# A change to a kernel

A Trainium2 kernel in raw Bass. Each change is traced through the code before it is run; then its result is given, and at the end why.

## The inputs

The reference program's inputs, by name, type and shape:

~~~text
x: float32 [32, 128, 128]
itok_B_0_2: int32 [32]
itok_B_0_7: int32 [32]
L0_cond_w1_nr: float32 [128, 128]
L0_cond_b1_nr: float32 [128]
L0_cond_w2_nr: float32 [128, 128]
L0_cond_b2_nr: float32 [128]
L0_cond_w1_tsr: float32 [128, 128]
L0_cond_b1_tsr: float32 [128]
L0_cond_w2_tsr: float32 [128, 128]
L0_cond_b2_tsr: float32 [128]
L0_cond_w1_sr: float32 [128, 256]
L0_cond_b1_sr: float32 [256]
L0_cond_w2_sr: float32 [256, 128]
L0_cond_b2_sr: float32 [128]
L0_cond_w3_sr: float32 [128, 128]
L0_cond_b3_sr: float32 [128]
L0_cond_gamma: float32 [128]
L0_cond_beta: float32 [128]
L1_cond_Wi: float32 [8, 128, 512]
L1_cond_bi: float32 [8, 512]
L1_cond_Wo: float32 [8, 512, 128]
L1_cond_bo: float32 [8, 128]
L1_cond_gamma: float32 [8, 128]
L1_cond_beta: float32 [8, 128]
~~~

## The kernel

This version passes the check below.

~~~python
from contextlib import ExitStack
import concourse.bass as bass
from concourse import mybir
P = 128
G = 4
ALU = mybir.AluOpType
ACT = mybir.ActivationFunctionType
F32 = mybir.dt.float32
F32R = mybir.dt.float32r
I32 = mybir.dt.int32
EPS0 = 1e-5
EPS1 = 1e-12
def conditional_then_expert_layers(nc, x, indices, w0, rows0, cols0_dram, wi, wo, b_hid_dram, rows1, out):
    N, S, H = x.shape
    _, E, I = wi.shape
    NG = N // G
    KI = I // P
    BR = 4
    NR, TSR, SR = range(3)
    AHEAD = 3
    assert S == P and H == P and I == 4 * P and NG % 2 == 0 and NG >= 6
    assert w0.shape == (H, 9 * H) and rows0.shape == (5 * H,) and rows1.shape == (3 * E * H,)
    with ExitStack() as ctx:
        def sb(name, shape, dt=F32):
            return ctx.enter_context(nc.sbuf_tensor(name, shape, dt))
        def psum(name, shape):
            return ctx.enter_context(nc.psum_tensor(name, shape, F32))
        def sem(name):
            return ctx.enter_context(nc.semaphore(name))
        ident = sb("ident", [P, P])
        raw_idx = sb("raw_idx", [P, 2, N], I32)
        idx_tmp = sb("idx_tmp", [1, 2, N], I32)
        is_sr = sb("is_sr", [P, N + G], I32)
        sr_mask = sb("sr_mask", [P, G], I32)
        branch = sb("branch", [1, N + 2 * G], I32)
        expert_of = sb("expert_of", [1, N], I32)
        x_in = sb("x_in", [P, 2, G, H])
        tok = sb("tok", [P, N, H])
        n_tok = sb("n_tok", [P, 2, G, H])
        x1T = sb("x1T", [P, N, S])
        w_in = sb("w_in", [P, 4, H])
        w_first = sb("w_first", [P, 2, G, H])
        w_last = sb("w_last", [P, BR, H])
        w_mid = sb("w_mid", [P, 2, H])
        gb0_row = sb("gb0_row", [P, 2, H])
        cols0 = sb("cols0", [P, 7])
        SR_HI, MID, GAMMA, BETA = range(3, 7)
        b_last = sb("b_last", [P, BR, H])
        wi_sb = sb("wi_sb", [P, E, I])
        wo_sb = sb("wo_sb", [P, E, KI, H])
        b_hid = sb("b_hid", [P, E, KI])
        w_hid = sb("w_hid", [P, 4, I])
        bo_row = sb("bo_row", [P, E, H])
        g1_row = sb("g1_row", [P, E, H])
        be1_row = sb("be1_row", [P, E, H])
        xT = sb("xT", [P, G, S])
        h_lo = sb("h_lo", [P, 2, G, S])
        h_hi = sb("h_hi", [P, G, S])
        h_sr = sb("h_sr", [P, G, S])
        hidT = sb("hidT", [P, 2, KI, S])
        stats0 = sb("stats0", [P, G, 6])
        mv0 = sb("mv0", [P, 2, G, 2])
        var0 = sb("var0", [P, 2, G])
        rstd0 = sb("rstd0", [P, 2, G])
        stats1 = sb("stats1", [P, 2, 6])
        mv1 = sb("mv1", [P, 2, 2, 2])
        var1 = sb("var1", [P, 2, 2])
        rstd1 = sb("rstd1", [P, 2, 2])
        eps0 = sb("eps0", [P, G])
        eps1 = sb("eps1", [P, 2])
        gelu_fetched = sb("gelu_fetched", [P, 1])
        minus_half = sb("minus_half", [P, G])
        p_xT = psum("p_xT", [P, G, S])
        p_hT = [psum(f"p_hT{k}", [P, G, S]) for k in range(2)]
        p_mid = psum("p_mid", [P, G, S])
        p_last = psum("p_last", [P, G, H])
        p_x1T = psum("p_x1T", [P, G, S])
        p_hid = [psum(f"p_hid{k}", [P, I]) for k in range(2)]
        p_out = (p_mid, p_xT)
        idx_loaded = sem("idx_loaded")
        x_loaded = [sem(f"x_loaded{k}") for k in range(2)]
        tok_start_loaded = sem("tok_start_loaded")
        tok_rest_loaded = sem("tok_rest_loaded")
        w_in_loaded = sem("w_in_loaded")
        cols0_loaded = sem("cols0_loaded")
        b_last_loaded = sem("b_last_loaded")
        b_hid_loaded = sem("b_hid_loaded")
        w0_loaded = sem("w0_loaded")
        wi_loaded = sem("wi_loaded")
        wo_loaded = sem("wo_loaded")
        bo_loaded = sem("bo_loaded")
        rows_loaded = sem("rows_loaded")
        zeroed = sem("zeroed")
        ident_made = sem("ident_made")
        idx_step = sem("idx_step")
        idx_ready = sem("idx_ready")
        psum_cleared = sem("psum_cleared")
        xT_done = sem("xT_done")
        xT_copied = sem("xT_copied")
        w_first_ready = sem("w_first_ready")
        lo_done = sem("lo_done")
        hi_done = sem("hi_done")
        h_ready = sem("h_ready")
        mid_done = sem("mid_done")
        sr_ready = sem("sr_ready")
        mask_ready = sem("mask_ready")
        selected = sem("selected")
        last_done = sem("last_done")
        xb_ready = sem("xb_ready")
        y_ready = sem("y_ready")
        stats0_ready = sem("stats0_ready")
        mv0_ready = sem("mv0_ready")
        var0_ready = sem("var0_ready")
        rstd0_ready = sem("rstd0_ready")
        n_ready = sem("n_ready")
        residual_ready = sem("residual_ready")
        x1T_done = sem("x1T_done")
        x1T_copied = sem("x1T_copied")
        p_x1T_free = sem("p_x1T_free")
        bo_ready = sem("bo_ready")
        biased = sem("biased")
        w_hid_ready = sem("w_hid_ready")
        hid_done = sem("hid_done")
        hidT_ready = sem("hidT_ready")
        o_done = sem("o_done")
        r_ready = sem("r_ready")
        stats1_ready = sem("stats1_ready")
        mv1_ready = sem("mv1_ready")
        var1_ready = sem("var1_ready")
        rstd1_ready = sem("rstd1_ready")
        centred = sem("centred")
        y1_ready = sem("y1_ready")
        stored = sem("stored")
        sp_passed = sem("sp_passed")
        dve_passed = sem("dve_passed")
        x_dram = x.rearrange("(g j) s h -> g s j h", j=G)
        out_dram = out.rearrange("(g j) s h -> g s j h", j=G)
        def wait_alone(eng, s, value, passed):
            eng.wait_ge(s, value)
            eng.sem_inc(passed, 1)
        def group(t, g):
            return t[:, bass.ds(g * G, G), :]
        registers = {}
        def load_values(eng, name, src, first, count, top):
            for k in range(count):
                if f"{name}{k}" not in registers:
                    registers[f"{name}{k}"] = eng.alloc_register(f"{name}{k}")
            regs = [registers[f"{name}{k}"] for k in range(count)]
            eng.load(regs, src[0:1, bass.ds(first, count)])
            return regs, lambda k: eng.snap(regs[k], min_val=0, max_val=top)
        block = ctx.enter_context(nc.Block())
        def row(ap, first, n, parts=P):
            return ap[first:first + n].rearrange("(a n) -> a n", a=1).broadcast_to([parts, n])
        def flat(t):
            return t.rearrange("p a h -> p (a h)")
        W0 = 3 * 16
        ROWS = 2 * 16
        ZEROED = 6
        FIRST, LAST = 3, NG - 2
        @block.sync
        def _(sp):
            def load_x(g, par):
                if g > 1:
                    sp.wait_ge(xT_done, g - 1)
                sp.dma_start(x_in[:, par], x_dram[g]).then_inc(x_loaded[par], 16)
            def token_major(first, count):
                return x[first * G:(first + count) * G].rearrange("n s h -> s n h")
            load_x(0, 0)
            sp.dma_start(flat(w_in[:]), w0[:, 0:4 * H]).then_inc(w_in_loaded, 16)
            load_x(1, 1)
            sp.dma_start(flat(w_mid[:]), w0[:, 7 * H:9 * H]).then_inc(w0_loaded, 16)
            sp.dma_start(flat(b_last[:, 0:3, :]), row(rows0, 0, 3 * H)).then_inc(b_last_loaded, 16)
            sp.dma_start(flat(w_last[:, 0:3, :]), w0[:, 4 * H:7 * H]).then_inc(w0_loaded, 16)
            sp.dma_start(tok[:, 0:2 * G, :], token_major(0, 2)).then_inc(tok_start_loaded, 16)
            sp.dma_start(flat(gb0_row[:]), row(rows0, 3 * H, 2 * H)).then_inc(w0_loaded, 16)
            sp.dma_start(b_hid[:], b_hid_dram).then_inc(b_hid_loaded, 16)
            load_x(2, 0)
            load_x(3, 1)
            sp.dma_start(tok[:, 2 * G:N, :], token_major(2, NG - 2)).then_inc(tok_rest_loaded, 16)
            sp.dma_start(flat(bo_row[:]), row(rows1, 0, E * H)).then_inc(bo_loaded, 16)
            load_x(4, 0)
            load_x(5, 1)
            sp.dma_start(wi_sb[:], wi).then_inc(wi_loaded, 16)
            for g in range(6, NG):
                load_x(g, g % 2)
            sp.dma_start(wo_sb[:], wo).then_inc(wo_loaded, 16)
            for k, t in enumerate((g1_row, be1_row)):
                sp.dma_start(flat(t[:]), row(rows1, (k + 1) * E * H, E * H)).then_inc(rows_loaded, 16)
            with sp.Fori(0, NG - 1) as g:
                wait_alone(sp, y1_ready, g * G + G, sp_passed)
                sp.dma_start(out_dram[bass.ds(g, 1)].rearrange("a s j h -> (a s) j h"),
                             group(tok, g)).then_inc(stored, 16)
            for first in (N - G, N - G + 2):
                sp.wait_ge(y1_ready, first + 2)
                sp.dma_start(out[first:first + 2].rearrange("n s h -> s n h"), tok[:, first:first + 2, :]).then_inc(stored, 16)
            sp.wait_ge(stored, 16 * (NG + 1))
        @block.gpsimd
        def _(pool):
            nc.gpsimd.memset(ident[:], 0.0).then_inc(zeroed, 1)
            pool.wait_ge(zeroed, 1)
            nc.gpsimd.affine_select(out=ident[:], in_=ident[:], compare_op=ALU.not_equal, fill=1.0, base=0,
                                    pattern=[[-1, P]], channel_multiplier=1).then_inc(ident_made, 1)
            nc.gpsimd.memset(b_last[:, 3, :], 0.0).then_inc(zeroed, 1)
            nc.gpsimd.memset(w_last[:, 3, :], 0.0).then_inc(zeroed, 1)
            nc.gpsimd.memset(minus_half[:], -0.5).then_inc(zeroed, 1)
            nc.gpsimd.memset(eps0[:], EPS0).then_inc(zeroed, 1)
            nc.gpsimd.memset(eps1[:], EPS1).then_inc(zeroed, 1)
            pool.wait_ge(zeroed, ZEROED)
            def add_last_bias(g):
                _, br = load_values(pool, "pool_br", branch, g * G, G, BR - 1)
                for j in range(G):
                    at = tok[:, bass.ds(g * G + j, 1), :]
                    nc.gpsimd.tensor_tensor(out=at, in0=at, in1=b_last[:, bass.ds(br(j), 1), :], op=ALU.add).then_inc(xb_ready, 1)
            def invert_deviation0(g, par):
                pool.wait_ge(mv0_ready, g * G + G)
                nc.gpsimd.tensor_tensor(out=var0[:, par, :], in0=mv0[:, par, :, 1], in1=eps0[:], op=ALU.add).then_inc(var0_ready, 1)
                pool.wait_ge(var0_ready, g + 1)
                nc.gpsimd.tensor_tensor(out=rstd0[:, par, :], in0=var0[:, par, :], in1=minus_half[:], op=ALU.pow).then_inc(rstd0_ready, 1)
            def residual(g, par):
                pool.wait_ge(n_ready, g * G + G)
                nc.gpsimd.tensor_tensor(out=group(tok, g), in0=n_tok[:, par],
                                        in1=gb0_row[:, 0:1, :].broadcast_to([P, G, H]), op=ALU.mult).then_inc(residual_ready, 1)
            def add_bo(i, e):
                nc.gpsimd.tensor_tensor(out=tok[:, bass.ds(i, 1), :], in0=tok[:, bass.ds(i, 1), :],
                                        in1=bo_row[:, bass.ds(e, 1), :], op=ALU.add).then_inc(biased, 1)
            def invert_deviation1(u, par):
                if not isinstance(u, int) or u > 1:
                    pool.wait_ge(y1_ready, 2 * u - 2)
                pool.wait_ge(mv1_ready, 2 * u + 2)
                nc.gpsimd.tensor_tensor(out=var1[:, par, :], in0=mv1[:, par, :, 1], in1=eps1[:], op=ALU.add).then_inc(var1_ready, 1)
                pool.wait_ge(var1_ready, u + 1)
                nc.gpsimd.tensor_tensor(out=rstd1[:, par, :], in0=var1[:, par, :], in1=minus_half[:, 0:2], op=ALU.pow).then_inc(rstd1_ready, 1)
            def step(g, par):
                if not isinstance(g, int) or g < NG - 1:
                    add_last_bias(g + 1)
                invert_deviation0(g, par)
                residual(g - 1, 1 - par)
            pool.wait_ge(idx_ready, 1)
            pool.wait_ge(b_last_loaded, 16)
            pool.wait_ge(tok_start_loaded, 16)
            add_last_bias(0)
            add_last_bias(1)
            pool.wait_ge(tok_rest_loaded, 16)
            invert_deviation0(0, 0)
            pool.wait_ge(w0_loaded, W0)
            step(1, 1)
            pool.wait_ge(bo_loaded, 16)
            nc.gpsimd.tensor_tensor(out=bo_row[:], in0=bo_row[:], in1=gb0_row[:, 1:2, :].broadcast_to([P, E, H]),
                                    op=ALU.add).then_inc(bo_ready, 1)
            step(2, 0)
            with pool.Fori(FIRST, LAST, 2) as g:
                step(g, 1)
                step(g + 1, 0)
            pool.wait_ge(residual_ready, 2)
            pool.wait_ge(bo_ready, 1)
            def group_step(q, first=False):
                _, ex = load_values(pool, "pool_ex", expert_of, q * G, G, E - 1)
                for j in range(G):
                    add_bo(q * G + j, ex(j))
                    if j % 2 == 1 and not first:
                        invert_deviation1(2 * q - 4 + j // 2, j // 2)
            group_step(0, True)
            step(NG - 1, 1)
            residual(NG - 1, 1)
            group_step(1, True)
            group_step(2)
            pool.wait_ge(residual_ready, NG)
            with pool.Fori(3, NG) as q:
                group_step(q)
            for u in range(2 * NG - 4, 2 * NG):
                invert_deviation1(u, u % 2)
        @block.tensor
        def _(pe):
            def transpose_x(g, par):
                pe.wait_ge(x_loaded[par], 8 * (g - par) + 16)
                for j in range(G):
                    mm = nc.tensor.transpose(p_xT[:, j, :], x_in[:, par, j, :], ident[:])
                mm.then_inc(xT_done, 1)
            def transpose_n(g, par):
                pe.wait_ge(n_ready, g * G + G)
                pe.wait_ge(p_x1T_free, g + 1)
                for j in range(G):
                    mm = nc.tensor.transpose(p_x1T[:, j, :], n_tok[:, par, j, :], ident[:])
                mm.then_inc(x1T_done, 1)
            def load_branches(g, par):
                return load_values(pe, f"pe_br{par}_", branch, g * G, G, BR - 1)
            def first_product(g, par, after_mid=True):
                pe.wait_ge(w_first_ready, g * G + G)
                if not isinstance(g, int) or g > 0:
                    pe.wait_ge(h_ready, (G + 1) * g)
                pe.wait_ge(xT_copied, g + 1)
                for j in range(G):
                    mm = nc.tensor.matmul(p_hT[0][:, j, :], w_first[:, par, j, :], xT[:, j, :], start=True, stop=True)
                    if j == 0 and after_mid:
                        mm.then_inc(mid_done, 1)
                mm.then_inc(lo_done, 1)
                nc.tensor.matmul(flat(p_hT[1][:]), w_in[:, 3, :], flat(xT[:]), start=True, stop=True).then_inc(hi_done, 1)
            def mid_product(g, par, c):
                for j in range(G):
                    with pe.If_eq(c[j], SR):
                        pe.wait_ge(h_ready, (G + 1) * (g + 1))
                        nc.tensor.matmul(p_mid[:, j, :], w_mid[:, 0, :], h_lo[:, par, j, :], start=True, stop=False)
                        nc.tensor.matmul(p_mid[:, j, :], w_mid[:, 1, :], h_hi[:, j, :], start=False, stop=True)
            def last_product(g, par, c):
                pe.wait_ge(selected, g + 1)
                if not isinstance(g, int) or g > 0:
                    pe.wait_ge(y_ready, g)
                for j in range(G):
                    slot = bass.ds(pe.snap(c[j], min_val=0, max_val=BR - 1), 1)
                    mm = nc.tensor.matmul(p_last[:, j, :], h_lo[:, par, j, :], flat(w_last[:, slot, :]), start=True, stop=True)
                mm.then_inc(last_done, 1)
            def step(g, par, transpose_back=True):
                before = branches[1 - par]
                mid_product(g - 1, 1 - par, before)
                first_product(g, par)
                if not isinstance(g, int) or g < NG - 1:
                    transpose_x(g + 1, 1 - par)
                load_branches(g, par)
                last_product(g - 1, 1 - par, before)
                if transpose_back:
                    transpose_n(g - 3, 1 - par)
            def keep_warm(count):
                for _ in range(count):
                    nc.tensor.transpose(p_x1T[:, 0, :], ident[:], ident[:])
            pe.wait_ge(ident_made, 1)
            keep_warm(9)
            transpose_x(0, 0)
            keep_warm(7)
            pe.wait_ge(w_in_loaded, 16)
            first_product(0, 0, after_mid=False)
            transpose_x(1, 1)
            pe.wait_ge(idx_ready, 1)
            branches = [load_branches(g, g)[0] for g in range(2)]
            pe.wait_ge(w0_loaded, W0)
            pe.wait_ge(psum_cleared, 1)
            pe.wait_ge(zeroed, ZEROED)
            step(1, 1, False)
            step(2, 0, False)
            with pe.Fori(FIRST, LAST, 2) as g:
                step(g, 1)
                step(g + 1, 0)
            step(NG - 1, 1)
            def hidden(i, slot, par, after_mid=False):
                pe.wait_ge(w_hid_ready, i + 1)
                for k in range(KI):
                    cols = slice(k * P, (k + 1) * P)
                    mm = nc.tensor.matmul(p_hid[par][:, cols], w_hid[:, slot, cols], flat(x1T[:, bass.ds(i, 1), :]),
                                          start=True, stop=True)
                    if k == 0 and after_mid:
                        mm.then_inc(mid_done, 1)
                mm.then_inc(hid_done, 1)
            def output(i, j, e):
                for k in range(KI):
                    if k % 2 == 0:
                        pe.wait_ge(hidT_ready, KI * i + k + 2)
                    mm = nc.tensor.matmul(p_out[j // 2][:, j % 2, :], hidT[:, j % 2, k, :],
                                          wo_sb[:, bass.ds(e, 1), k, :].rearrange("p a h -> p (a h)"),
                                          start=(k == 0), stop=(k == KI - 1))
                mm.then_inc(o_done, 1)
            mid_product(NG - 1, 1, branches[1])
            hidden(0, 0, 0, after_mid=True)
            hidden(1, 1, 1)
            last_product(NG - 1, 1, branches[1])
            _, e0 = load_values(pe, "pe_e0_", expert_of, 0, G - 1, E - 1)
            pe.wait_ge(wo_loaded, 16)
            def group_step(q, first=False, last=False):
                for j in range(G):
                    i = q * G + j
                    if j == G - 1 and not last:
                        pe.wait_ge(x1T_copied, q + 2)
                    if j < G - 1 + (not last) and not (first and j == 0):
                        hidden(i + 1, (j + 1) % 4, (j + 1) % 2)
                    if first and j != 1:
                        g = NG - 3 + (j + 1) // 2
                        transpose_n(g, g % 2)
                    if j % 2 == 0 and not first:
                        pe.wait_ge(r_ready, 2 * q + j // 2 - 1)
                    if j == G - 1:
                        load_values(pe, "pe_ex", expert_of, i, 1 if last else G, E - 1)
                    output(i, j, e0(j) if first and j < G - 1 else pe.snap(registers[f"pe_ex{(j + 1) % G}"], min_val=0, max_val=E - 1))
            group_step(0, first=True)
            with pe.Fori(1, NG - 1) as q:
                group_step(q)
            group_step(NG - 1, last=True)
        @block.scalar
        def _(act):
            act.dma_start(flat(raw_idx[:]), indices.rearrange("(a b) n -> a (b n)", a=1).broadcast_to([P, 2 * N])).then_inc(idx_loaded, 16)
            act.dma_start(cols0[:], cols0_dram).then_inc(cols0_loaded, 16)
            act.wait_ge(zeroed, ZEROED)
            nc.scalar.activation(gelu_fetched[:], eps0[:, 0:1], ACT.Gelu)
            def copy_xT(g):
                act.wait_ge(xT_done, g + 1)
                nc.scalar.copy(xT[:], p_xT[:]).then_inc(xT_copied, 1)
            def gelu_in(g, par):
                _, br = load_values(act, "act_br", branch, g * G, G, BR - 1)
                act.wait_ge(lo_done, g + 1)
                for j in range(G):
                    nc.scalar.activation(h_lo[:, par, j:j + 1, :], p_hT[0][:, j:j + 1, :], ACT.Gelu,
                                         bias=cols0[:, bass.ds(br(j), 1)]).then_inc(h_ready, 1)
                act.wait_ge(hi_done, g + 1)
                nc.scalar.activation(h_hi[:], p_hT[1][:], ACT.Gelu, bias=cols0[:, SR_HI:SR_HI + 1]).then_inc(h_ready, 1)
            def gelu_mid(g):
                act.wait_ge(mid_done, g + 1)
                nc.scalar.activation(h_sr[:], p_mid[:], ACT.Gelu, bias=cols0[:, MID:MID + 1]).then_inc(sr_ready, 1)
            def copy_x1T(g):
                act.wait_ge(x1T_done, g + 1)
                nc.scalar.activation(group(x1T, g), p_x1T[:], ACT.Identity, bias=cols0[:, BETA:BETA + 1],
                                     scale=cols0[:, GAMMA:GAMMA + 1]).then_inc(x1T_copied, 1)
                act.wait_ge(x1T_copied, g + 1)
                act.sem_inc(p_x1T_free, 1)
            def step(g, par, transpose_back=True):
                gelu_mid(g - 1)
                gelu_in(g, par)
                copy_xT(g + 1)
                if transpose_back:
                    copy_x1T(g - 3)
            act.sem_inc(p_x1T_free, 1)
            copy_xT(0)
            act.wait_ge(idx_ready, 1)
            act.wait_ge(cols0_loaded, 16)
            gelu_in(0, 0)
            copy_xT(1)
            step(1, 1, False)
            step(2, 0, False)
            with act.Fori(FIRST, LAST, 2) as g:
                step(g, 1)
                step(g + 1, 0)
            _, ex = load_values(act, "act_e0_", expert_of, 0, G, E - 1)
            def place_w_hid(i):
                nc.scalar.copy(w_hid[:, i:i + 1, :], wi_sb[:, bass.ds(ex(i), 1), :]).then_inc(w_hid_ready, 1)
            gelu_mid(NG - 2)
            gelu_in(NG - 1, 1)
            act.wait_ge(wi_loaded, 16)
            place_w_hid(0)
            place_w_hid(1)
            copy_x1T(NG - 4)
            gelu_mid(NG - 1)
            place_w_hid(2)
            place_w_hid(3)
            act.wait_ge(b_hid_loaded, 16)
            def gelu_hidden(i, par, e):
                act.wait_ge(hid_done, i + 1)
                for k in range(KI):
                    nc.scalar.activation(hidT[:, par, k, :], p_hid[par][:, k * P:(k + 1) * P], ACT.Gelu,
                                         bias=b_hid[:, bass.ds(e, 1), k]).then_inc(hidT_ready, 1)
            def group_step(q, first=False):
                _, ex = load_values(act, "act_ex", expert_of, q * G, G, E - 1)
                for j in range(G):
                    gelu_hidden(q * G + j, j % 2, ex(j))
                    if first and j != 1:
                        copy_x1T(NG - 3 + (j + 1) // 2)
            group_step(0, first=True)
            with act.Fori(1, NG) as q:
                group_step(q)
        @block.vector
        def _(dve):
            dve.wait_ge(idx_loaded, 16)
            nc.vector.tensor_scalar(idx_tmp[:, 0, :], raw_idx[0:1, 0, :], 0, 8, ALU.is_lt, ALU.mult).then_inc(idx_step, 1)
            nc.vector.tensor_scalar(idx_tmp[:, 1, :], raw_idx[0:1, 1, :], 0, E, ALU.is_lt, ALU.mult).then_inc(idx_step, 1)
            nc.vector.tensor_scalar(branch[:, 0:N], raw_idx[0:1, 0, :], 0, 3, ALU.max, ALU.min).then_inc(idx_step, 1)
            dve.wait_ge(idx_step, 3)
            nc.vector.tensor_tensor(branch[:, 0:N], branch[:, 0:N], idx_tmp[:, 0, :], ALU.add).then_inc(idx_step, 1)
            nc.vector.tensor_tensor(expert_of[:], raw_idx[0:1, 1, :], idx_tmp[:, 1, :], ALU.add).then_inc(idx_step, 1)
            nc.vector.memset(branch[:, N:N + 2 * G], 0).then_inc(idx_step, 1)
            dve.wait_ge(idx_step, 6)
            nc.vector.tensor_scalar(branch[:, 0:N], branch[:, 0:N], 3, None, ALU.min).then_inc(idx_step, 1)
            nc.vector.tensor_scalar(expert_of[:], expert_of[:], 0, E - 1, ALU.max, ALU.min).then_inc(idx_step, 1)
            dve.wait_ge(idx_step, 8)
            nc.vector.nop().then_inc(idx_ready, 1)
            def place_w_first(g, par):
                _, br = load_values(dve, "dve_br", branch, g * G, G, BR - 1)
                if not isinstance(g, int) or g > 1:
                    dve.wait_ge(lo_done, g - 1)
                for j in range(G):
                    nc.vector.tensor_copy(w_first[:, par, j:j + 1, :], w_in[:, bass.ds(br(j), 1), :]).then_inc(w_first_ready, 1)
            dve.wait_ge(w_in_loaded, 16)
            place_w_first(0, 0)
            nc.vector.memset(p_mid[:], 0.0).then_inc(psum_cleared, 1)
            place_w_first(1, 1)
            nc.vector.tensor_scalar(is_sr[:, 0:N], raw_idx[:, 0, :], SR, None, ALU.is_equal).then_inc(idx_step, 1)
            nc.vector.memset(is_sr[:, N:N + G], 0).then_inc(idx_step, 1)
            dve.wait_ge(idx_step, 10)
            def select(g, par):
                wait_alone(dve, sr_ready, g + 1, dve_passed)
                nc.vector.copy_predicated(h_lo[:, par], sr_mask[:, :, None].broadcast_to([P, G, S]), h_sr[:]).then_inc(selected, 1)
            def set_mask(g):
                if not isinstance(g, int) or g > 0:
                    dve.wait_ge(selected, g)
                nc.vector.tensor_copy(sr_mask[:], is_sr[:, bass.ds(g * G, G)]).then_inc(mask_ready, 1)
            def norm0(g, par, reuse=True):
                dve.wait_ge(rstd0_ready, g + 1)
                if reuse:
                    dve.wait_ge(x1T_done, g - 1)
                    dve.wait_ge(residual_ready, g - 1)
                for j in range(G):
                    nc.vector.tensor_scalar(n_tok[:, par, j:j + 1, :], tok[:, bass.ds(g * G + j, 1), :],
                                            mv0[:, par, j, 0:1], rstd0[:, par, j:j + 1],
                                            ALU.subtract, ALU.mult).then_inc(n_ready, 1)
            def step(g, par):
                dve.wait_ge(last_done, g + 1)
                dve.wait_ge(xb_ready, g * G + G)
                nc.vector.tensor_tensor(group(tok, g), p_last[:], group(tok, g), ALU.add).then_inc(y_ready, 1)
                wait_alone(dve, y_ready, g + 1, dve_passed)
                for j in range(G):
                    nc.vector.bn_stats(stats0[:, j, :], flat(tok[:, bass.ds(g * G + j, 1), :])).then_inc(stats0_ready, 1)
                if not isinstance(g, int) or g < NG - 1:
                    dve.wait_ge(mask_ready, g + 2)
                    select(g + 1, 1 - par)
                wait_alone(dve, stats0_ready, g * G + G, dve_passed)
                for j in range(G):
                    nc.vector.bn_aggr(mv0[:, par, j, :], stats0[:, j, :]).then_inc(mv0_ready, 1)
                if not isinstance(g, int) or g > 0:
                    norm0(g - 1, 1 - par, reuse=not isinstance(g, int) or g > 2)
                if not isinstance(g, int) or g < NG - 2:
                    set_mask(g + 2)
                if not isinstance(g, int) or g + 3 < NG:
                    place_w_first(g + 3, 1 - par)
            def place_w_hid(i, slot, e):
                if not isinstance(i, int) or i > 3:
                    dve.wait_ge(hid_done, i - 3)
                nc.vector.tensor_copy(w_hid[:, slot:slot + 1, :], wi_sb[:, bass.ds(e, 1), :]).then_inc(w_hid_ready, 1)
            place_w_first(2, 0)
            set_mask(0)
            dve.wait_ge(mask_ready, 1)
            select(0, 0)
            set_mask(1)
            for g in range(FIRST):
                step(g, g % 2)
            with dve.Fori(FIRST, LAST, 2) as g:
                step(g, 1)
                step(g + 1, 0)
            step(NG - 1, 1)
            def pair_step(u, par, before=None, then=()):
                pair = tok[:, bass.ds(u * 2, 2), :]
                dve.wait_ge(o_done, 2 * u + 2)
                dve.wait_ge(biased, 2 * u + 2)
                nc.vector.tensor_tensor(pair, p_out[par][:, 0:2, :], pair, ALU.add).then_inc(r_ready, 1)
                if before is not None:
                    dve.wait_ge(mv1_ready, 2 * u)
                    centre(u - 1, 1 - par, before)
                for args in then[0:1]:
                    place_w_hid(*args)
                wait_alone(dve, r_ready, u + 1, dve_passed)
                for j in range(2):
                    nc.vector.bn_stats(stats1[:, j, :], flat(tok[:, bass.ds(2 * u + j, 1), :])).then_inc(stats1_ready, 1)
                for args in then[1:2]:
                    place_w_hid(*args)
                wait_alone(dve, stats1_ready, 2 * u + 2, dve_passed)
                for j in range(2):
                    nc.vector.bn_aggr(mv1[:, par, j, :], stats1[:, j, :]).then_inc(mv1_ready, 1)
                if before is not None:
                    scale(u - 1, 1 - par, before)
            def centre(u, par, e):
                for j in range(2):
                    rj = tok[:, bass.ds(2 * u + j, 1), :]
                    nc.vector.scalar_tensor_tensor(out=rj, in0=rj, scalar=mv1[:, par, j, 0:1],
                                                   in1=g1_row[:, bass.ds(e[j], 1), :],
                                                   op0=ALU.subtract, op1=ALU.mult).then_inc(centred, 1)
            def scale(u, par, e):
                dve.wait_ge(rstd1_ready, u + 1)
                dve.wait_ge(centred, 2 * u + 2)
                for j in range(2):
                    rj = tok[:, bass.ds(2 * u + j, 1), :]
                    nc.vector.scalar_tensor_tensor(out=rj, in0=rj, scalar=rstd1[:, par, j:j + 1],
                                                   in1=be1_row[:, bass.ds(e[j], 1), :],
                                                   op0=ALU.mult, op1=ALU.add).then_inc(y1_ready, 1)
            _, ex = load_values(dve, "dve_ex", expert_of, G, G - 1, E - 1)
            dve.wait_ge(w_hid_ready, G)
            dve.wait_ge(wi_loaded, 16)
            place_w_hid(4, 0, ex(0))
            norm0(NG - 1, 1)
            dve.wait_ge(rows_loaded, ROWS)
            pair_step(0, 0, then=((5, 1, ex(1)), (6, 2, ex(2))))
            def group_step(q, last=False):
                n = G + AHEAD + (1 if last else G)
                _, ex = load_values(dve, "dve_ex", expert_of, q * G - G, n, E - 1)
                e = {k - G: ex(k) for k in range(n) if last or k < G or k >= G + AHEAD}
                first = q * G + AHEAD
                pair_step(2 * q - 1, 1, before=(e[-4], e[-3]),
                          then=((first, 3, e[3]),) if last else ((first, 3, e[3]), (first + 1, 0, e[4])))
                pair_step(2 * q, 0, before=(e[-2], e[-1]),
                          then=() if last else ((first + 2, 1, e[5]), (first + 3, 2, e[6])))
                return [e[j] for j in range(G)] if last else None
            with dve.Fori(1, NG - 1) as q:
                group_step(q)
            e = group_step(NG - 1, last=True)
            dve.wait_ge(mv1_ready, N - 2)
            centre(2 * NG - 2, 0, e[0:2])
            pair_step(2 * NG - 1, 1)
            scale(2 * NG - 2, 0, e[0:2])
            dve.wait_ge(mv1_ready, N)
            centre(2 * NG - 1, 1, e[2:4])
            scale(2 * NG - 1, 1, e[2:4])
def kernel(**inputs):
    import numpy as _np
    import concourse.bacc as _bacc
    from concourse import mybir as _mybir
    from concourse.bass_utils import run_bass_kernel_spmd as _run
    a0 = {k[len("L0_cond_"):]: _np.asarray(v) for k, v in inputs.items() if k.startswith("L0_cond_")}
    a1 = {k[len("L1_cond_"):]: _np.asarray(v) for k, v in inputs.items() if k.startswith("L1_cond_")}
    h = a0["w1_nr"].shape[0]
    laid_out = {
        "x": _np.asarray(inputs["x"]),
        "indices": _np.stack([_np.asarray(inputs["itok_B_0_2"]), _np.asarray(inputs["itok_B_0_7"])]),
        "w0": _np.concatenate([a0["w1_nr"], a0["w1_tsr"], a0["w1_sr"], a0["w2_nr"], a0["w2_tsr"], a0["w3_sr"],
                               a0["w2_sr"][:h], a0["w2_sr"][h:]], axis=1),
        "rows0": _np.concatenate([a0["b2_nr"], a0["b2_tsr"], a0["b3_sr"], a0["gamma"], a0["beta"]]),
        "cols0": _np.stack([a0["b1_nr"], a0["b1_tsr"], a0["b1_sr"][:h], a0["b1_sr"][h:], a0["b2_sr"],
                            a0["gamma"], a0["beta"]], axis=1),
        "wi": a1["Wi"].transpose(1, 0, 2),
        "wo": a1["Wo"].reshape(a1["Wo"].shape[0], -1, h, h).transpose(2, 0, 1, 3),
        "b_hid": a1["bi"].reshape(-1, a1["bi"].shape[1] // h, h).transpose(2, 0, 1),
        "rows1": _np.concatenate([a1["bo"].ravel(), a1["gamma"].ravel(), a1["beta"].ravel()]),
    }
    nc = _bacc.Bacc("TRN2", target_bir_lowering=False, num_devices=1)
    arrays, args = {}, []
    for name, a in laid_out.items():
        a = _np.ascontiguousarray(a)
        arrays[f"in_{name}_dram"] = a
        args.append(nc.dram_tensor(f"in_{name}_dram", a.shape, _mybir.dt.from_np(a.dtype), kind="ExternalInput").ap())
    args.append(nc.dram_tensor("out_0_dram", laid_out["x"].shape, _mybir.dt.float32, kind="ExternalOutput").ap())
    conditional_then_expert_layers(nc, *args)
    r = _run(nc, [arrays], core_ids=[0])
    return r.results[0]["out_0_dram"]
~~~

## The check

Each version is built for the chip and then run in the instruction-level simulator with its race detector on. The run must end, and the outputs must be finite and agree with the reference within bounds. A version can fail by a data race, a semaphore race, a deadlock, NaN or inf, wrong values, a read of memory that it has not written, or a refusal by the build. The simulator fills memory that was never written with NaN and refuses most reads of bytes that still belong to an earlier tile. The race detector takes semaphore waits and drains, with what follows from them, as order. Queue order serves between TensorE's matmuls and transposes, except in the row-tile case below; on another engine it does not order a compute instruction's write after an earlier compute instruction's read, whatever the distance. It also counts as data races, when nothing orders them, two engines on one PSUM bank and 32-partition quadrant, reads included; two matmuls from different row tiles of one tiling mode into one bank and quadrant; and two Pool instructions in which different Q7 cores both read or both write the same 16 partitions, the cores being counted from each operand's start partition. A wait on an engine's compute instruction covers its earlier compute instructions. Most reads of SBUF or PSUM bytes last written under another tensor's name are refused, padding included.

## Change 1, to the kernel above

~~~diff
--- before.py
+++ after.py
@@ -116,7 +116,6 @@
         residual_ready = sem("residual_ready")
         x1T_done = sem("x1T_done")
         x1T_copied = sem("x1T_copied")
-        p_x1T_free = sem("p_x1T_free")
         bo_ready = sem("bo_ready")
         biased = sem("biased")
         w_hid_ready = sem("w_hid_ready")
@@ -278,7 +277,6 @@
                 mm.then_inc(xT_done, 1)
             def transpose_n(g, par):
                 pe.wait_ge(n_ready, g * G + G)
-                pe.wait_ge(p_x1T_free, g + 1)
                 for j in range(G):
                     mm = nc.tensor.transpose(p_x1T[:, j, :], n_tok[:, par, j, :], ident[:])
                 mm.then_inc(x1T_done, 1)
@@ -286,8 +284,6 @@
                 return load_values(pe, f"pe_br{par}_", branch, g * G, G, BR - 1)
             def first_product(g, par, after_mid=True):
                 pe.wait_ge(w_first_ready, g * G + G)
-                if not isinstance(g, int) or g > 0:
-                    pe.wait_ge(h_ready, (G + 1) * g)
                 pe.wait_ge(xT_copied, g + 1)
                 for j in range(G):
                     mm = nc.tensor.matmul(p_hT[0][:, j, :], w_first[:, par, j, :], xT[:, j, :], start=True, stop=True)
@@ -303,8 +299,6 @@
                         nc.tensor.matmul(p_mid[:, j, :], w_mid[:, 1, :], h_hi[:, j, :], start=False, stop=True)
             def last_product(g, par, c):
                 pe.wait_ge(selected, g + 1)
-                if not isinstance(g, int) or g > 0:
-                    pe.wait_ge(y_ready, g)
                 for j in range(G):
                     slot = bass.ds(pe.snap(c[j], min_val=0, max_val=BR - 1), 1)
                     mm = nc.tensor.matmul(p_last[:, j, :], h_lo[:, par, j, :], flat(w_last[:, slot, :]), start=True, stop=True)
@@ -367,11 +361,13 @@
                 for j in range(G):
                     i = q * G + j
                     if j == G - 1 and not last:
-                        pe.wait_ge(x1T_copied, q + 2)
+                        pe.wait_ge(x1T_copied, 2 if first else NG)
                     if j < G - 1 + (not last) and not (first and j == 0):
                         hidden(i + 1, (j + 1) % 4, (j + 1) % 2)
                     if first and j != 1:
                         g = NG - 3 + (j + 1) // 2
+                        if j == G - 1:
+                            pe.wait_ge(x1T_copied, g)
                         transpose_n(g, g % 2)
                     if j % 2 == 0 and not first:
                         pe.wait_ge(r_ready, 2 * q + j // 2 - 1)
@@ -406,15 +402,12 @@
                 act.wait_ge(x1T_done, g + 1)
                 nc.scalar.activation(group(x1T, g), p_x1T[:], ACT.Identity, bias=cols0[:, BETA:BETA + 1],
                                      scale=cols0[:, GAMMA:GAMMA + 1]).then_inc(x1T_copied, 1)
-                act.wait_ge(x1T_copied, g + 1)
-                act.sem_inc(p_x1T_free, 1)
             def step(g, par, transpose_back=True):
                 gelu_mid(g - 1)
                 gelu_in(g, par)
                 copy_xT(g + 1)
                 if transpose_back:
                     copy_x1T(g - 3)
-            act.sem_inc(p_x1T_free, 1)
             copy_xT(0)
             act.wait_ge(idx_ready, 1)
             act.wait_ge(cols0_loaded, 16)
@@ -469,8 +462,6 @@
             nc.vector.nop().then_inc(idx_ready, 1)
             def place_w_first(g, par):
                 _, br = load_values(dve, "dve_br", branch, g * G, G, BR - 1)
-                if not isinstance(g, int) or g > 1:
-                    dve.wait_ge(lo_done, g - 1)
                 for j in range(G):
                     nc.vector.tensor_copy(w_first[:, par, j:j + 1, :], w_in[:, bass.ds(br(j), 1), :]).then_inc(w_first_ready, 1)
             dve.wait_ge(w_in_loaded, 16)
@@ -487,11 +478,8 @@
                 if not isinstance(g, int) or g > 0:
                     dve.wait_ge(selected, g)
                 nc.vector.tensor_copy(sr_mask[:], is_sr[:, bass.ds(g * G, G)]).then_inc(mask_ready, 1)
-            def norm0(g, par, reuse=True):
+            def norm0(g, par):
                 dve.wait_ge(rstd0_ready, g + 1)
-                if reuse:
-                    dve.wait_ge(x1T_done, g - 1)
-                    dve.wait_ge(residual_ready, g - 1)
                 for j in range(G):
                     nc.vector.tensor_scalar(n_tok[:, par, j:j + 1, :], tok[:, bass.ds(g * G + j, 1), :],
                                             mv0[:, par, j, 0:1], rstd0[:, par, j:j + 1],
@@ -510,7 +498,7 @@
                 for j in range(G):
                     nc.vector.bn_aggr(mv0[:, par, j, :], stats0[:, j, :]).then_inc(mv0_ready, 1)
                 if not isinstance(g, int) or g > 0:
-                    norm0(g - 1, 1 - par, reuse=not isinstance(g, int) or g > 2)
+                    norm0(g - 1, 1 - par)
                 if not isinstance(g, int) or g < NG - 2:
                     set_mask(g + 2)
                 if not isinstance(g, int) or g + 3 < NG:
@@ -519,6 +507,7 @@
                 if not isinstance(i, int) or i > 3:
                     dve.wait_ge(hid_done, i - 3)
                 nc.vector.tensor_copy(w_hid[:, slot:slot + 1, :], wi_sb[:, bass.ds(e, 1), :]).then_inc(w_hid_ready, 1)
+            dve.wait_ge(lo_done, 1)
             place_w_first(2, 0)
             set_mask(0)
             dve.wait_ge(mask_ready, 1)
~~~

### Trace

1. Hunks in order, without judgement.
- Semaphore `p_x1T_free` is gone from the declarations. `transpose_n` loses its wait on it (PSUM `p_x1T`).
- `first_product` loses `h_ready >= 5g` (PSUM `p_hT[0]`, `p_hT[1]`).
- `last_product` loses `y_ready >= g` (PSUM `p_last`).
- TensorE `group_step`: the `x1T_copied` threshold changes from `q + 2` to `2 if first else NG`, and a new wait `x1T_copied >= g` stands before the j=3 transpose (`x1T`, `p_x1T`).
- ScalarE loses its self-wait on `x1T_copied` and both `sem_inc(p_x1T_free, 1)` lines.
- `place_w_first` loses `lo_done >= g - 1`, and a single `dve.wait_ge(lo_done, 1)` stands before `place_w_first(2, 0)` (`w_first`).
- `norm0` loses the `reuse` argument and the waits `x1T_done >= g - 1` and `residual_ready >= g - 1` (`n_tok`); its caller is adapted.
NG = 8 serves for numbers below, so the loops cover g = 3..6.

2. Does `transpose_n` still follow the previous ScalarE read of `p_x1T`? In TensorE `step(g)`, `transpose_n(g - 3, ...)` comes after `last_product(g - 1, ...)`, which waits `selected >= g`. That comes from `select(g-1)`, behind `sr_ready >= g`, raised by `gelu_mid(g-1)`. In the ScalarE queue `gelu_mid(g-1)` opens step(g), right after `copy_x1T(g-4)` closed step(g-1). The Trainium skill's PSUM page calls the ScalarE queue strict FIFO, and the check says a wait on an engine's compute instruction covers its earlier compute instructions. At g=3 only `keep_warm`, on TensorE itself, wrote the bank. At g=5, `transpose_n(2)` follows `copy_x1T(1)`. At g=7, `transpose_n(4)` waits `selected >= 7`, from `gelu_mid(6)`, which follows `copy_x1T(3)` from step(6). The loop is ordered.

3. What of the three transposes in the first `group_step`?
- j=0: `transpose_n(5)` needs `copy_x1T(4)`. The preceding `last_product(7)` waits `selected >= 8`, hence `gelu_mid(7)`, which ScalarE issues after `copy_x1T(NG - 4)`. Covered.
- j=2: `transpose_n(6)` needs `copy_x1T(5)`. `output(1)` at j=1 waits `hidT_ready` up to 8, which is the end of `gelu_hidden(1)`, behind `copy_x1T(5)` in the queue. Covered.
- j=3: `transpose_n(7)` needs `copy_x1T(6)`. The new `x1T_copied >= 7` is exactly copies 0..6.

4. Can these new waits hang? `copy_x1T(6)` needs `x1T_done >= 7`, given at j=2, and `gelu_hidden(2)`, whose `hidden(2)` was issued at j=1. So the j=3 wait can be met. For q=1 the wait is for 8: `copy_x1T(7)` needs `transpose_n(7)`, issued at q=0 j=3, and `gelu_hidden(3)`, whose hidden was issued at j=2. No cycle comes from them. At q=0, `hidden(4)` reads group 1 and 2 copies suffice; later trips wait for all 8. Only ScalarE increments this semaphore, in order.

5. Does `first_product(g)` still follow `gelu_in(g-1)`, which reads both `p_hT` banks? The remaining `xT_copied >= g + 1` is met by `copy_xT(g)`. ScalarE issues that after `gelu_in(g-1)` in step(g-1): `gelu_in(0, 0)` then `copy_xT(1)` for g=1, and step(6) for g=7. Covered. `mid_product` keeps its own `h_ready` wait before reading `h_lo` and `h_hi`.

6. Is `p_last` free before `last_product(g)`? `selected >= g + 1` comes from `select(g)`, which VectorE issues in step(g-1) after the `tensor_tensor` reading `p_last` and after `wait_alone(dve, y_ready, g, ...)`. For g=1 that is step(0); for g=7 it is step(6). The explicit self-wait settles it.

7. Does removing ScalarE's self-wait expose one of its own buffers? Its outputs (`gelu_fetched`, `xT`, `h_lo`, `h_hi`, `h_sr`, `w_hid`, `x1T`, `hidT`) are never its later inputs. Overwrites pass through TensorE: `copy_xT(g+1)` follows `hi_done >= g + 1`, and `h_hi` is rewritten behind that same wait, which follows `xT_copied`. Nothing opens here.

8. `place_w_first(g+3)` in VectorE step(g) overwrites the slot read by `first_product(g+1)`. Step(g) opens with `last_done >= g + 1`, and `last_product(g)` is issued in TensorE step(g+1) after `first_product(g+1)`. For g=0, group 3 overwrites slot 1, and `last_done >= 1` follows `first_product(1)`. For the spare trip g=6, `last_done >= 7` follows `first_product(7)`. Group 2 overwrites slot 0, and `lo_done >= 1` follows `first_product(0)`. Ordered.

9. `norm0(g)` overwrites `n_tok[:, g % 2]`, last read by `residual(g-2)` and `transpose_n(g-2)`. First the Pool read: `rstd0_ready >= g + 1` comes from `invert_deviation0(g)` in Pool step(g); `residual(g-2)` was in Pool step(g-1). Covered, including g=7, where `residual(5)` was in step(6).

10. Now the TensorE read for calls inside VectorE step(g+1). That step has waited `last_done >= g + 2`, so `last_product(g+1)` in TensorE step(g+2) or the tail is complete. `transpose_n(g-2)` was issued in TensorE step(g+1), earlier. For `norm0(2)` that is `transpose_n(0)`; for `norm0(6)`, `last_done >= 8` follows `transpose_n(4)`. These hold.

11. The call outside `step` is different: `norm0(NG - 1, 1)`, after the loop. It writes `n_tok[:, 1]`, which holds group NG-3 = 5. The reader `transpose_n(5, 1)` is not in a TensorE step; it sits in `group_step(0, first=True)` at j=0, after `last_product(7)` and after `pe.wait_ge(wo_loaded, 16)`.
What has VectorE waited on by then?
- `last_done >= 8`: `last_product(7)`, before that transpose.
- `w_hid_ready >= 4`: ScalarE up to `place_w_hid(3)`, behind `copy_x1T(4)`, so only `transpose_n(4)`.
- `hid_done >= 1` in `place_w_hid(4, ...)`: `hidden(0)`, still earlier.
- `rstd0_ready >= 8`: Pool's `invert_deviation0(7)`, behind `mv0_ready`, which descends from those same earlier TensorE products.
None reaches `transpose_n(5)`. The deleted `x1T_done >= g - 1`, at g=7 a wait for 6, covered exactly transposes 0..5.

12. Could the transpose be forced in the other direction? `transpose_n(5)` waits only `n_ready >= 24`, whereas `norm0(7)` raises 29 to 32. Nothing orders read and write either way. Should the write win, `p_x1T` takes group 7's normalised tokens in place of group 5's, which would also give wrong values; the missing order is there on any timing.

13. Weighing: the other removals are implied by `selected`, `xT_copied`, `last_done`, `rstd0_ready`, `hidT_ready` or the new waits. The tail `norm0(NG - 1, 1)` against `transpose_n(NG - 3, 1)` on `n_tok[:, 1]` is unordered on every schedule. The forecast is a reported data race in SBUF, ahead of any value comparison.

Verdict before the run: it fails with a data race (chance of passing: 4 in 100).

### Result

The version failed with a data race.

~~~text
RaceCondition: Single-core race (core 0)
WRITE(n_tok) without proper synchronization with prior op READ(n_tok) which is PE instruction #167, but this WRITE is only synchronized with PE instructions through #166.
Prior Instruction I-1325 :  PE Matmult wait:S[n_ready]>=24 out=[dt.float32@p_x1T_set:[[512, 128], [1, 128]]] in=[dt.float32@ident_set:[[128, 128], [1, 128]], dt.float32@n_tok_set+512:[[1024, 128], [1, 128]]] start_tensor_calc=True stop_tensor_calc=True is_transpose=True tile_size=(128, 128) tile_position=(0, 0) 
Current Instruction I-3069 : DVE TensorScalarPtr wait:S[rstd0_ready]>=8 out=[dt.float32@n_tok_set+512:[[1024, 128], [1, 128]]] in=[dt.float32@tok_set+3584:[[4096, 128], [1, 128]], dt.float32@mv0_set+8:[[16, 128], [1, 1]], dt.float32@rstd0_set+4:[[8, 128], [1, 1]]] op0=AluOpType.subtract reverse0=False op1=AluOpType.mult reverse1=False apply_transpose=False is_tensor_scalar_addr=False is_scalar_tensor_tensor=False is_tensor_tensor_scan=False negate_second_output=False  update:S[n_ready]++1
~~~

## Trying a fix

Step 11 found it: PE #167 is `transpose_n(5, 1)`, waiting `n_ready` 24, and the DVE write is `norm0(NG - 1, 1)` at `rstd0_ready` 8; offset 512 is `n_tok` slot 1. This call alone needs `x1T_done >= NG - 2`, six transposes.

~~~diff
--- before.py
+++ after.py
@@ -558,4 +558,5 @@
             dve.wait_ge(wi_loaded, 16)
             place_w_hid(4, 0, ex(0))
+            dve.wait_ge(x1T_done, NG - 2)
             norm0(NG - 1, 1)
             dve.wait_ge(rows_loaded, ROWS)
~~~

Six increments cover transposes 0 to 5, so the slot is read before it is rewritten. The wait can be met: `transpose_n(5)` needs only `n_ready >= 24`, raised in the loop, and earlier TensorE work; `hidden(4)`, `transpose_n(7)` and their waits come later. `residual(5)` stays covered by `rstd0_ready >= 8`. A fault in the expert tail that the early stop hid is the remaining risk, a small one, since its new `x1T_copied` counts recount correctly. Chance of passing: 93 in 100.

The patched version passed the check.

The run confirms the forecast for the simulator; the patched version was not run on a chip. One wait, an order the change had removed, cures the fault and keeps the other removals. The try's "earlier TensorE work" includes `pe.wait_ge(wo_loaded, 16)`, which stands ahead of `transpose_n(5)` and needs nothing from VectorE's tail. The new wait would also serve before `place_w_hid(4, 0, ex(0))`, untested.

## Why change 1 failed

The deciding rule comes from the check and the message: a write after another engine's read is a race unless waits or drains, with what follows from them, order it behind that read. Before the change, `dve.wait_ge(x1T_done, g - 1)` inside `norm0` protected the tail call as well.

A chip is at risk too: the Trainium skill's overview says engines run in parallel and unsynchronised access to the same memory is a real hazard. A transpose delayed by `wo_loaded` could read group 7's values (not run).

The trace in hindsight. Step 11 decided it, by taking the call outside `step` separately from the calls of step 10. Step 12 rightly ruled out an order in the other direction.

The patched version restores one wait and passes. That settles, for the check, the closures of steps 2 to 10: the other dropped waits and the changed `x1T_copied` thresholds need nothing more there, though no run tested them one by one. Step 12's wrong values, should the write win, were not run.

To carry over. When a wait is removed from a helper because other waits around one of its calls imply it, check each other call separately: here the tail call's TensorE reader stood behind `last_product(7)`, whereas inside `step` every earlier TensorE reader of the slot stood ahead of the `last_product` that the step had waited for.
